# A change to a kernel

A Trainium2 kernel in raw Bass. Each change is traced through the code before it is run; then its result is given, and at the end why.

## The inputs

From the reference program:

~~~python
kernel_name = 'mk_adj_ffn_d4_adj_r2_1f68c5'
~~~

The reference program's inputs, by name, type and shape:

~~~text
x: float32 [1354, 256]
adj: float32 [1354, 1354]
L0_gnn_W_stack: float32 [2, 256, 512]
L0_ffn_Wr0: float32 [256, 4]
L0_ffn_W1_0: float32 [4, 256, 1024]
L0_ffn_b1_0: float32 [4, 1024]
L0_ffn_W2_0: float32 [4, 1024, 256]
L0_ffn_b2_0: float32 [4, 256]
L0_ffn_Wr1: float32 [256, 8]
L0_ffn_W1_1: float32 [8, 256, 1024]
L0_ffn_b1_1: float32 [8, 1024]
L0_ffn_W2_1: float32 [8, 1024, 256]
L0_ffn_b2_1: float32 [8, 256]
L1_gnn_W: float32 [256, 256]
L1_gnn_U: float32 [256, 256]
L1_ffn_ln_scale: float32 [256]
L1_ffn_ln_bias: float32 [256]
L1_ffn_shared_in_w: float32 [1024, 256]
L1_ffn_shared_out_w: float32 [256, 512]
L1_ffn_shared_out_b: float32 [256]
L1_ffn_expert_in_w: float32 [1024, 256]
L1_ffn_expert_out_weight: float32 [8, 256, 512]
L1_ffn_expert_out_bias: float32 [8, 256]
L1_ffn_group_gate_w: float32 [2, 256]
L1_ffn_expert_gate_w: float32 [8, 256]
L1_ffn_group_bias: float32 [2]
L1_ffn_expert_bias: float32 [8]
L2_gnn_W: float32 [256]
L2_ffn_gate_Wk: float32 [256, 256]
L2_ffn_gate_bk: float32 [256]
L2_ffn_expert_queries: float32 [8, 256]
L2_ffn_Wqkv: float32 [8, 768, 256]
L2_ffn_bqkv: float32 [8, 768]
L2_ffn_Wo: float32 [8, 256, 256]
L2_ffn_bo: float32 [8, 256]
L2_ffn_g1: float32 [8, 256]
L2_ffn_be1: float32 [8, 256]
L2_ffn_W1: float32 [8, 1024, 256]
L2_ffn_bf1: float32 [8, 1024]
L2_ffn_W2: float32 [8, 256, 1024]
L2_ffn_bf2: float32 [8, 256]
L2_ffn_g2: float32 [8, 256]
L2_ffn_be2: float32 [8, 256]
L3_gnn_W: float32 [256, 256]
L3_ffn_Wg: float32 [256, 8]
L3_ffn_W1: float32 [8, 256, 256]
L3_ffn_b1: float32 [8, 256]
L3_ffn_W2: float32 [8, 256, 256]
L3_ffn_b2: float32 [8, 256]
L3_ffn_gamma: float32 [8, 256]
L3_ffn_beta: float32 [8, 256]
~~~

## The kernel

This version passes the check below. Parts that the changes do not touch are left out, as marked.

~~~python
from contextlib import ExitStack
import numpy as np
import concourse.bass as bass
from concourse import mybir
F32 = mybir.dt.float32
F32R = mybir.dt.float32r
BF16 = mybir.dt.bfloat16
ALU = mybir.AluOpType
ACT = mybir.ActivationFunctionType
AX_X = mybir.AxisListType.X
P = 128
N = 1354
D = 256
KD = D // P
NB = -(-N // P)
NP = NB * P
CH = 3
CW = -(-N // CH)
NT = CH * CW
TG = [(0, 4), (4, 4), (8, 3)]
KCH = [(0, 512), (512, 512), (1024, N - 1024)]
BANK = 512
# ... lines 23 to 27 left out
class Pool:
    def __init__(self, nc, ctx, tag):
        self.nc, self.ctx, self.tag = nc, ctx, tag
    def sb(self, name, shape, dt=F32):
        return self.ctx.enter_context(self.nc.sbuf_tensor(f"{self.tag}_{name}", shape, dt))
    def ps(self, name, shape, dt=F32):
        return self.ctx.enter_context(self.nc.psum_tensor(f"{self.tag}_{name}", shape, dt))
    def sem(self, name):
        return self.ctx.enter_context(self.nc.semaphore(f"{self.tag}_{name}"))
def slab(nc, s, name, width):
    at = -(-nc.sbuf_base // 32) * 32
# ... lines 39 to 42 left out
    at = slab(nc, s, name, shape[1] * shape[2])
    return [nc.alloc_sbuf_tensor_at(f"{s.tag}_{name}_{kind}", shape, dt, offset=at) for kind, dt in
            (("whole", F32), ("low", F32R))]
def chain(eng, sem, count=0):
    n = [count]
    def link(instruction):
        n[0] += 1
        instruction.then_inc(sem, 1)
        eng.wait_ge(sem, n[0])
    return link
# ... lines 53 to 63 left out
        block = ctx.enter_context(nc.Block())
        @block.sync
        def _(sync):
            sync.dma_start(g.x[:], x.rearrange("(b p) d -> p b d", p=P)).then_inc(x_loaded, 16)
            sync.wait_ge(blanked, 1)
            sync.dma_start(g.source_dram[N:N + 1, :], g.blank[0:1, :]).then_inc(g.filled, 16)
            for half in range(HID // D):
                sync.dma_start(g.hidden_dram[N:N + 1, half * D:(half + 1) * D], g.blank[0:1, :]).then_inc(g.filled, 16)
            sync.dma_start(g.made_dram[0:PADS, :].rearrange("(t p) d -> p t d", p=P),
                           g.blank[:].unsqueeze(1).to_broadcast([P, TILES_MAX, D])).then_inc(g.filled, 16)
            sync.wait_ge(x_loaded, 16)
# ... lines 75 to 96 left out
        stats = s.sb("stats", [P, NB, 6])
        mean_var = s.sb("mean_var", [P, NB, 2])
# ... lines 99 to 101 left out
        v_step, std_done, normed = s.sem("v_step"), s.sem("std_done"), s.sem("normed")
# ... lines 103 to 105 left out
        block = ctx.enter_context(nc.Block())
        if early is not None:
            @block.sync
            def _(sync):
                early(sync)
# ... lines 111 to 157 left out
        self.tiles = [s.sb(f"{name}{i}", [P, KD, dram.shape[1]]) for i, dram in enumerate(drams)]
        self.loaded = s.sem(f"{name}_loaded")
# ... lines 160 to 162 left out
def stage_project(nc, g, tag, src_t, w_dram, feature_major, token_major, adjacency=False, held=None, split=False):
    cols = w_dram.shape[1]
    tiles = [(c0 + j * P, target, j) for c0, target in feature_major for j in range(KD)]
    with ExitStack() as ctx:
        s = Pool(nc, ctx, tag)
        w, w_loaded, count = held or (s.sb("w", [P, KD, cols]), s.sem("w_loaded"), 16)
        wide = [s.ps(f"wide{i}", [P, CH, BANK]) for i in range(2)]
        row = [s.ps(f"row{i}", [P, BANK]) for i in range(2)]
        pads_zero = s.sem("pads_zero")
        wide_full, row_full = s.sem("wide_full"), s.sem("row_full")
        wide_read_act, wide_read_dve = s.sem("wide_read_act"), s.sem("wide_read_dve")
        row_read_act, row_read_dve = s.sem("row_read_act"), s.sem("row_read_dve")
        block = ctx.enter_context(nc.Block())
        @block.sync
        def _(sync):
            if held is None:
                sync.dma_start(w[:], w_dram.rearrange("(k p) o -> p k o", p=P)).then_inc(w_loaded, 16)
        @block.gpsimd
        def _(pool):
            if adjacency:
                load_adjacency(g, pool)
            blank = [each for _, target in feature_major for each in (target if split else [target])]
            for each in blank:
                nc.gpsimd.memset(each[:, :, NT:NP].bitcast(F32), 0.0).then_inc(pads_zero, 1)
            pool.wait_ge(pads_zero, len(blank))
# ... lines 188 to 247 left out
def stage_graph_attention(nc, g, tag, q_t, k_t, v, finish, masked_rows=None, high=None):
    with ExitStack() as ctx:
# ... lines 250 to 262 left out
        inv = s.sb("inv", [P, NB])
# ... lines 264 to 267 left out
        scores_full, turned_full, out_full = s.sem("scores_full"), s.sem("turned_full"), s.sem("out_full")
        max_done, exp_done, e_pad = s.sem("max_done"), s.sem("exp_done"), s.sem("e_pad")
        e_t_done, finished, v_step = s.sem("e_t_done"), s.sem("finished"), s.sem("v_step")
# ... lines 271 to 276 left out
        block = ctx.enter_context(nc.Block())
        if masked_rows is not None:
            @block.sync
            def _(sync):
                for b in range(NB):
                    if b >= 2:
                        sync.wait_ge(max_done, b - 1)
                    sync.dma_start(rows[b % 2][:], masked_rows[b * P:(b + 1) * P, 0:N]).then_inc(rows_loaded[b % 2], 16)
# ... lines 285 to 375 left out
        def _(dve):
# ... lines 377 to 393 left out
            def e_low(b, c):
                t0, n = TG[c]
# ... lines 396 to 423 left out
def gat_layers(nc, g, w_stack, held):
    layers = w_stack.shape[0]
    for layer in range(layers):
        with ExitStack() as ctx:
            s = Pool(nc, ctx, f"gat{layer}")
            wh_t, ws_t = ([s.sb(f"{n}_{kind}", [P, KD, NP], F32R) for kind in ("high", "low")] for n in ("wh_t", "ws_t"))
            wh = [s.sb(f"wh_{kind}", [P, NB, D], F32R) for kind in ("high", "low")]
            stage_project(nc, g, f"gat{layer}p", g.xn_t, w_stack[layer], [(0, wh_t), (D, ws_t)], (0, wh),
                          adjacency=layer == 0, held=(held.tiles[layer], held.loaded, 16 * layers), split=True)
            last_layer = layer == layers - 1
            def finish(link, b, out, inv, scratch):
                link(nc.vector.scalar_tensor_tensor(out=scratch[:], in0=out, scalar=inv, in1=g.xn[:, b, :],
                                                    op0=ALU.mult, op1=ALU.add))
                leaky = nc.vector.scalar_tensor_tensor(out=g.xn[:, b, :], in0=scratch[:], scalar=0.01, in1=scratch[:],
                                                       op0=ALU.mult, op1=ALU.max)
                if not last_layer:
                    return leaky
                link(leaky)
                return nc.vector.tensor_tensor(g.x[:, b, :], g.x[:, b, :], g.xn[:, b, :], ALU.add)
            stage_graph_attention(nc, g, f"gat{layer}a", wh_t, ws_t, wh, finish,
                                  high=(wh_t[0], ws_t[0], wh[0]))
        if not last_layer:
            stage_norm(nc, g, f"gat{layer}t", g.xn, None, g.xn_t)
def masked_attention(nc, g, w, u, adj, held):
    with ExitStack() as ctx:
# ... lines 449 to 453 left out
        def finish(link, b, out, inv, scratch):
            return nc.vector.scalar_tensor_tensor(out=g.x[:, b, :], in0=out, scalar=inv, in1=g.x[:, b, :],
                                                  op0=ALU.mult, op1=ALU.add)
# ... lines 457 to 488 left out
def divide_by_sum(link, nc, values, col, width, eps=None):
# ... lines 490 to 499 left out
    for _ in steps:
        pass
def stage_route(nc, g, tag, src_t, width, rule, weights, mask, held, keys=None):
    with ExitStack() as ctx:
        s = Pool(nc, ctx, tag)
        w, w_loaded, bias_all, loads_of = held
# ... lines 506 to 508 left out
        ps = s.ps("ps", [P, NB, width])
        full, v_step = s.sem("full"), s.sem("v_step")
# ... lines 511 to 519 left out
        block = ctx.enter_context(nc.Block())
        @block.tensor
        def _(pe):
            pe.wait_ge(w_loaded, 16 * loads)
# ... lines 524 to 539 left out
        def _(act):
            if keys is not None:
                act.wait_ge(fold_full, 1)
                nc.scalar.activation(folded[:], fold[:], ACT.Copy).then_inc(fold_read, 1)
            act.wait_ge(exp_asked, 1)
            nc.scalar.activation(weights_view, weights_view, ACT.Exp).then_inc(exp_done, 1)
        @block.vector
        def _(dve):
            link = chain(dve, v_step)
            if keys is not None:
                dve.wait_ge(w_loaded, 16 * loads)
# ... lines 551 to 553 left out
            if rule == "grouped":
                dve.wait_ge(w_loaded, 16 * loads)
# ... lines 556 to 574 left out
            scale = D ** -0.5 if rule == "keys" else 1.0
# ... lines 576 to 593 left out
def stage_spread(nc, g, tag, coefficients, width, table_dram, acc, add, mask=None, mask_dram=None):
    with ExitStack() as ctx:
# ... lines 596 to 601 left out
        row = [s.ps(f"row{i}", [P, BANK]) for i in range(2)]
        loaded, turned_full, turned_read = s.sem("loaded"), s.sem("turned_full"), s.sem("turned_read")
        row_full, row_read, stored = s.sem("row_full"), s.sem("row_read"), s.sem("stored")
        block = ctx.enter_context(nc.Block())
        @block.sync
        def _(sync):
            sync.dma_start(table[:], table_dram).then_inc(loaded, 16)
            if mask is not None:
                sync.wait_ge(turned_read, 2 * CH)
                sync.dma_start(mask_dram[0:width, :], mask_sb[:, 0:NT]).then_inc(stored, 16)
                sync.wait_ge(stored, 16)
        @block.tensor
        def _(pe):
# ... lines 615 to 622 left out
            pe.wait_ge(loaded, 16)
            for b in range(NB):
                if b >= 2:
                    pe.wait_ge(row_read, b - 1)
                nc.tensor.matmul(row[b % 2][:, 0:D], turned_sb[:, b * P:(b + 1) * P], table[:], start=True, stop=True)\
                    .then_inc(row_full, 1)
        @block.scalar
        def _(act):
            n_read = 0
            for src, into, sb in ((coefficients, turned, turned_sb), (mask, mask_ps, mask_sb)):
                if src is None:
                    continue
                for c, (b0, n) in enumerate(TG):
                    n_read += 1
                    act.wait_ge(turned_full, n_read)
                    nc.scalar.activation(sb[:, b0 * P:(b0 + n) * P], into[:, c, 0:n * P], ACT.Copy).then_inc(turned_read, 1)
        @block.vector
        def _(dve):
            for b in range(NB):
                dve.wait_ge(row_full, b + 1)
                if add:
                    nc.vector.tensor_tensor(acc[:, b, :], row[b % 2][:, 0:D], acc[:, b, :], ALU.add).then_inc(row_read, 1)
                else:
                    nc.vector.tensor_copy(acc[:, b, :], row[b % 2][:, 0:D]).then_inc(row_read, 1)
def stage_aggregate(nc, g, tag, values, width, finish, rows=None, gain=None, gain_loaded=None):
    with ExitStack() as ctx:
        s = Pool(nc, ctx, tag)
        high, low = (s.sb(n, [P, NB, width], F32R) for n in ("high", "low"))
        wide = s.sb("wide", [P, 2, NB, P], F32R)
        out = [s.ps(f"out{i}", [P, BANK]) for i in range(4)]
        scaled, high_done, low_done, wide_done = (s.sem(n) for n in ("scaled", "high_done", "low_done", "wide_done"))
        out_full, out_read = s.sem("out_full"), s.sem("out_read")
        block = ctx.enter_context(nc.Block())
        @block.scalar
        def _(act):
            def widen(b):
                if b == 0:
                    act.wait_ge(g.adj_loaded, 16 * g.adj_loads)
                if b >= 2:
                    act.wait_ge(out_full, b - 1)
                nc.scalar.activation(wide[:, b % 2, :, :], g.adj_t[:, :, b * P:(b + 1) * P], ACT.Copy).then_inc(wide_done, 1)
            for c, (b0, n) in enumerate(TG):
                if rows is not None:
                    act.wait_ge(scaled, c + 1)
                nc.scalar.activation(high[:, b0:b0 + n, :], values[:, b0:b0 + n, :], ACT.Copy).then_inc(high_done, 1)
# ... lines 668 to 672 left out
        def _(dve):
            def scale(c):
                b0, n = TG[c]
                nc.vector.tensor_tensor(values[:, b0:b0 + n, :], rows[:, b0:b0 + n, :],
                                        gain[:].unsqueeze(1).to_broadcast([P, n, width]), ALU.mult).then_inc(scaled, 1)
            if rows is not None:
                dve.wait_ge(gain_loaded, 16)
                scale(0)
            for c, (b0, n) in enumerate(TG):
                if rows is not None and c + 1 < len(TG):
                    scale(c + 1)
                dve.wait_ge(high_done, c + 1)
                nc.vector.tensor_tensor(low[:, b0:b0 + n, :], values[:, b0:b0 + n, :], high[:, b0:b0 + n, :], ALU.subtract)\
                    .then_inc(low_done, 1)
            for b in range(NB):
                dve.wait_ge(out_full, b + 1)
                finish(b, out[b % 4][:, 0:width]).then_inc(out_read, 1)
        @block.tensor
        def _(pe):
            for b in range(NB):
                pe.wait_ge(wide_done, b + 1)
                if b >= 4:
                    pe.wait_ge(out_read, b - 3)
                for t in range(NB):
                    if b == 0:
                        pe.wait_ge(low_done, t // 4 + 1)
                    for part in (high, low):
                        last = nc.tensor.matmul(out[b % 4][:, 0:width], wide[:, b % 2, t, :], part[:, t, :],
                                                start=(t == 0 and part is high), stop=(t == NB - 1 and part is low))
                last.then_inc(out_full, 1)
def aggregate_only(nc, g, a):
    with ExitStack() as ctx:
        s = Pool(nc, ctx, "agg")
        hidden = s.sb("hidden", [P, NB, D])
        def finish(b, out):
            return nc.vector.tensor_tensor(g.x[:, b, :], out, g.x[:, b, :], ALU.add)
        stage_aggregate(nc, g, "agga", hidden, D, finish, g.xn, g.gain, g.gain_loaded)
TINY = 1e-10
ARTANH_TOP = 1.0 - 1e-7
# ... lines 712 to 739 stand in the diff
    def hand(instruction):
        n[0] += 1
        instruction.then_inc(own, 1)
    def take():
# ... lines 744 to 906 stand in the diff
def stage_gated_hidden(nc, g, tag, src_t, held, h, sorting):
    full = N // P
    with ExitStack() as ctx:
        s = Pool(nc, ctx, tag)
        sort = Sorting(nc, g, s, *sorting)
        w, w_loaded = held.w_in, held.w_in_loaded
        gate = [s.sb(f"gate{i}", [P, NT]) for i in range(2)]
        h_rows = s.sb("h_rows", [P, 3, HID])
        wide = [s.ps(f"wide{i}", [P, CH, BANK]) for i in range(2)]
        pad, a_full, b_full, gate_done, h_done = (s.sem("pad"), s.sem("a_full"), s.sem("b_full"), s.sem("gate_done"),
                                                  s.sem("h_done"))
        rows_full, row_gate_done, rows_done = s.sem("rows_full"), s.sem("row_gate_done"), s.sem("rows_done")
        kept = [s.sem(f"kept{k}") for k in range(3)]
        block = ctx.enter_context(nc.Block())
        @block.sync
        def _(sync):
            for b in range(NB):
                n = rows_of(b)
                sync.wait_ge(rows_done, b + 1)
                sync.dma_start(g.hidden_dram[b * P:b * P + n, :], h_rows[0:n, b % 3, :]).then_inc(kept[b % 3], 16)
            for k in range(3):
                sync.wait_ge(kept[k], 16 * ((NB + 2 - k) // 3))
            sort.rows_kept(sync, None)
        @block.gpsimd
        def _(pool):
            sort.constants(pool)
            nc.gpsimd.memset(h[:, :, NT:NP], 0.0).then_inc(pad, 1)
            pool.wait_ge(pad, 1)
        @block.tensor
        def _(pe):
            sort.pe_logits(pe)
            pe.wait_ge(w_loaded[0], 16)
            for j in range(HT):
                for half, (done, read) in enumerate(((a_full, gate_done), (b_full, h_done))):
                    if j:
                        pe.wait_ge(read, j)
                    for c in range(CH):
                        for k in range(KD):
                            last = nc.tensor.matmul(wide[half][:, c, 0:CW],
# ... lines 946 to 954 left out
            pe.wait_ge(w_loaded[1], 16)
            for b in range(NB):
# ... lines 957 to 963 left out
                for half in range(2):
                    for k in range(KD):
                        last = nc.tensor.matmul(wide[b % 2][:, half, :], src_t[:, k, b * P:(b + 1) * P],
# ... lines 967 to 969 left out
        def _(act):
            sort.act_exp(act)
            for j in range(HT):
# ... lines 973 to 979 left out
                nc.scalar.activation(gate[j % 2][:].rearrange("p (c n) -> p c n", c=CH), wide[0][:, :, 0:CW], ACT.Silu)\
                    .then_inc(gate_done, 1)
            sort.act_turn(act, 2)
            for b in range(NB):
# ... lines 984 to 988 left out
                nc.scalar.activation(gate[b % 2][:, 0:HID], wide[b % 2][:, 0, :], ACT.Silu).then_inc(row_gate_done, 1)
# ... lines 990 to 1009 left out
def stage_routed_tiles(nc, g, tag, h, held, plan, bias_dram):
    tiles = plan.tiles
    with ExitStack() as ctx:
# ... lines 1013 to 1017 left out
        row = [s.ps(f"row{i}", [P, BANK]) for i in range(2)]
        spare = [s.ps(f"spare{i}", [P, BANK]) for i in range(4)]
# ... lines 1020 to 1024 left out
        block = ctx.enter_context(nc.Block())
        @block.sync
        def _(sync):
            back.load_table(sync)
            back.load(sync, sent, all_sent)
# ... lines 1030 to 1047 left out
        def _(pe):
# ... lines 1049 to 1081 left out
            back.spread(pe, spare + turned + row, lambda eng: eng.wait_ge(y_done, tiles))
        @block.scalar
        def _(act):
            for i in range(tiles):
                act.wait_ge(turned_full, i + 1)
                if i >= 2:
                    act.wait_ge(done, i - 1)
                nc.scalar.activation(hg_t[:, i % 2, :, :], turned[i % 2][:].rearrange("p (k q) -> p k q", k=HT), ACT.Copy)\
                    .then_inc(turned_read, 1)
        @block.vector
        def _(dve):
            for b in range(NB):
                dve.wait_ge(shared_full, b + 1)
                nc.vector.tensor_tensor(g.x[:, b, :], spare[b % 4][:, 0:D], g.x[:, b, :], ALU.add).then_inc(shared_added, 1)
# ... lines 1096 to 1138 left out
                def _(sync):
                    sync.wait_ge(held.affine_loaded, 16)
                @block.gpsimd
                def _(pool):
                    nc.gpsimd.memset(counts[:, :, experts], 1.0).then_inc(ones, 1)
                    pool.wait_ge(ones, 1)
# ... lines 1145 to 1149 left out
HEADS = 8
HD = D // HEADS
QR = 3 * HD
CHOICES = 2
# ... lines 1154 to 1163 left out
        self.experts, self.tiles, self.width = experts, tiles_for(experts), width
# ... lines 1165 to 1170 left out
def stage_plan(nc, g, tag, weights, mask, plan, coef=None, src=None):
    experts, tiles = plan.experts, plan.tiles
    wide, pairs = (NB + 1) * experts, CHOICES * NB
    unchosen = coef is None
    with ExitStack() as ctx:
# ... lines 1176 to 1185 left out
        sums, end = s.sb("sums", [P, experts, experts]), s.sb("end", [P, experts])
        begin = s.sb("begin", [P, experts])
        place, second, part = (s.sb(n, [P, NB, experts]) for n in ("place", "second", "part"))
# ... lines 1189 to 1194 left out
        spare, token, home = s.sb("spare", [P, tiles]), s.sb("token", [P, tiles]), s.sb("home", [P, tiles])
# ... lines 1196 to 1201 left out
        made, shaped, v_step, rank_full = s.sem("made"), s.sem("shaped"), s.sem("v_step"), s.sem("rank_full")
        hot, marked, found_full, kept = s.sem("hot"), s.sem("marked"), s.sem("found_full"), s.sem("kept")
        turned_full, turned_read = s.sem("turned_full"), s.sem("turned_read")
        block = ctx.enter_context(nc.Block())
        @block.sync
        def _(sync):
            if src is not None:
                full = N // P
                sync.dma_start(g.source_dram[0:full * P, :].rearrange("(b p) d -> p b d", p=P), src[:, 0:full, :])\
                    .then_inc(kept, 16)
                sync.dma_start(g.source_dram[full * P:N, :], src[0:N - full * P, full, :]).then_inc(kept, 16)
                sync.wait_ge(kept, 32)
            sync.wait_ge(g.filled, 16 * FILLS)
# ... lines 1215 to 1257 left out
        def _(act):
            for c, (b0, n) in enumerate(TG):
                act.wait_ge(turned_full, c + 1)
                nc.scalar.activation(plan.coef_t[:, b0 * P:(b0 + n) * P], turned[:, c, 0:n * P], ACT.Copy).then_inc(turned_read, 1)
            act.wait_ge(hot, 1)
            act.wait_ge(v_step, 5)
            nc.scalar.activation(marks[:, :, :, 0, :].rearrange("p c b t -> p (c b) t"),
                                 in_tile[:].rearrange("p c b t -> p (c b) t"), ACT.Copy, scale=one_up[:]).then_inc(marked, 1)
            nc.scalar.activation(marks[:, 1, :, 2, :], in_tile[:, 1, :, :], ACT.Copy).then_inc(marked, 1)
# ... lines 1267 to 1340 left out
    def __init__(self, nc, g, s, plan, src_t, width, rule, weights, mask, coef, held, keys=None):
        self.nc, self.g, self.plan, self.src_t, self.width, self.rule = nc, g, plan, src_t, width, rule
        self.weights, self.mask, self.coef, self.keys = weights, mask, coef, keys
        self.w, self.w_loaded, self.bias_all, self.loads = held
        experts, tiles = plan.experts, plan.tiles
# ... lines 1346 to 1360 left out
        self.sums, self.end = s.sb("sums", [P, experts, experts]), s.sb("end", [P, experts])
        self.begin = s.sb("begin", [P, experts])
        self.place, self.second, self.part = (s.sb(n, [P, NB, experts]) for n in ("place", "second", "part"))
# ... lines 1364 to 1369 left out
        self.spare, self.token, self.home = s.sb("spare", [P, tiles]), s.sb("token", [P, tiles]), s.sb("home", [P, tiles])
# ... lines 1371 to 1377 left out
        self.ps = self.small[:, 0:NB * width].rearrange("p (b e) -> p b e", b=NB)
# ... lines 1379 to 1391 left out
        nc, experts, tiles = self.nc, self.plan.experts, self.plan.tiles
# ... lines 1393 to 1435 left out
        wide = (NB + 1) * experts
# ... lines 1437 to 1466 left out
        values = self.work[3][:, :, 0:4] if self.rule == "grouped" else self.weights[:]
# ... lines 1468 to 1487 left out
        nc, g, width, rule, weights, mask, ps = self.nc, self.g, self.width, self.rule, self.weights, self.mask, self.ps
        w_loaded, loads, bias_all, logits, work, cols = self.w_loaded, self.loads, self.bias_all, self.logits, self.work, self.cols
        r_step, logits_full, exp_asked, exp_done = self.r_step, self.logits_full, self.exp_asked, self.exp_done
        folded = self.folded if self.keys is not None else None
        link = chain(dve, r_step)
# ... lines 1493 to 1537 left out
        experts, tiles, pairs = plan.experts, plan.tiles, CHOICES * NB
        steps, below, number, number_f, places, places_f, one_up = self.steps, self.below, self.number, self.number_f, self.places, self.places_f, self.one_up
        block_of, taken, more, count, needed, sums, end = self.block_of, self.taken, self.more, self.count, self.needed, self.sums, self.end
        begin, place, second, part, last_place, both_places, slot = self.begin, self.place, self.second, self.part, self.last_place, self.both_places, self.slot
        tile_of, spot, in_tile, at_spot, marks, passed, owner_f = self.tile_of, self.spot, self.in_tile, self.at_spot, self.marks, self.passed, self.owner_f
        spare, token, home, pads, pad_f, made, shaped = self.spare, self.token, self.home, self.pads, self.pad_f, self.made, self.shaped
        v_step, rank_full, hot, marked, found_full, rank, found = self.v_step, self.rank_full, self.hot, self.marked, self.found_full, self.rank, self.found
        link = chain(dve, v_step)
# ... lines 1546 to 1595 left out
        link(nc.vector.scalar_tensor_tensor(out=spot[:], in0=tile_of[:], scalar=-float(P), in1=slot[:],
                                            op0=ALU.mult, op1=ALU.add))
# ... lines 1598 to 1609 left out
        for half in (slice(0, NB), slice(NB, pairs)):
# ... lines 1611 to 1649 left out
        link(nc.vector.scalar_tensor_tensor(out=home[:], in0=token[:], scalar=2.0, in1=found[:, 2, :],
                                            op0=ALU.mult, op1=ALU.add))
        yield
        link(nc.vector.scalar_tensor_tensor(out=token[:], in0=spare[:], scalar=float(N + 1), in1=token[:],
                                            op0=ALU.mult, op1=ALU.add))
# ... lines 1655 to 1666 left out
def take(steps, count, marker=None):
    n = 0
    for at in steps:
        if at is not None and at == marker:
            return
        n += 1
        if marker is None and n >= count:
            return
# ... lines 1675 to 1683 left out
    held = {}
# ... lines 1685 to 1690 left out
    def __init__(self, nc, g, s, plan, acc, table_dram, add, pads=False, lent=None):
        self.nc, self.g, self.plan, self.acc, self.add = nc, g, plan, acc, add
        self.table_dram, self.pads = table_dram, plan.experts if pads else 0
        self.table, self.with_first = lent or (s.sb("ret_table", [plan.width, D]), s.sb("ret_first", [P, 2, D]))
        self.table_loaded, self.row_full = s.sem("ret_table_loaded"), s.sem("ret_row_full")
# ... lines 1696 to 1702 left out
        for sem, count in zip(sent, counts):
# ... lines 1704 to 1758 left out
    tiles = plan.tiles
# ... lines 1760 to 1770 left out
        wide = [s.ps(f"wide{i}", [P, BANK]) for i in range(4)]
        row = [s.ps(f"row{i}", [P, BANK]) for i in range(2)]
# ... lines 1773 to 1782 left out
        block = ctx.enter_context(nc.Block())
# ... lines 1784 to 1967 left out
KEY_BANKS = 4
# ... lines 1969 to 2018 left out
        def _(pool):
            sort.constants(pool)
# ... lines 2021 to 2150 left out
SMALL = 4
# ... lines 2152 to 2958 left out
        def _(pool):
            pool.sem_clear(range(used[0], used[-1] + 1))
# ... lines 2961 to 2966 left out
        def _(sync):
            full = N // P
            sync.dma_start(out[0:full * P, :].rearrange("(b p) d -> p b d", p=P), g.x[:, 0:full, :]).then_inc(stored, 16)
            sync.dma_start(out[full * P:N, :], g.x[0:N - full * P, full, :]).then_inc(stored, 16)
            sync.wait_ge(stored, 32)
# ... lines 2972 to 3094 left out
~~~

## The check

Each version is built for the chip and then run in the instruction-level simulator with its race detector on. The run must end, and the outputs must be finite and agree with the reference within bounds. A version can fail by a data race, a semaphore race, a deadlock, NaN or inf, wrong values, a read of memory that it has not written, or a refusal by the build. The simulator fills memory that was never written with NaN and refuses most reads of bytes that still belong to an earlier tile. The race detector takes semaphore waits and drains, with what follows from them, as order. Queue order serves between TensorE's matmuls and transposes, except in the row-tile case below; on another engine it does not order a compute instruction's write after an earlier compute instruction's read, whatever the distance. It also counts as data races, when nothing orders them, two engines on one PSUM bank and 32-partition quadrant, reads included; two matmuls from different row tiles of one tiling mode into one bank and quadrant; and two Pool instructions in which different Q7 cores both read or both write the same 16 partitions, the cores being counted from each operand's start partition. A wait on an engine's compute instruction covers its earlier compute instructions. Most reads of SBUF or PSUM bytes last written under another tensor's name are refused, padding included.

## Change 1, to the kernel above

~~~diff
--- before.py
+++ after.py
@@ -712,28 +712,19 @@
 SERIES_BELOW = 0.25
 def hyperbolic(nc, g, a, held):
     with ExitStack() as ctx:
-        s = Pool(nc, ctx, "hyp")
-        mx = s.sb("mx", [P, NB, D + 2])
-        gathered = s.sb("gathered", [P, NB, D + 2])
-        prod = s.sb("prod", [P, NB, D])
-        stage_project(nc, g, "hypw", g.xn_t, a["L3_gnn_W"], [], (0, prod), adjacency=True, held=(held.tiles[0], held.loaded, 16))
-        stage_hyperbolic_values(nc, g, prod, mx)
-        def finish(b, out):
-            return nc.vector.tensor_copy(gathered[:, b, :], out)
-        stage_aggregate(nc, g, "hypa", mx, D + 2, finish)
-        stage_hyperbolic_end(nc, g, gathered)
-def artanh(link, nc, x, log_plus, log_minus, series, square, out):
-    link(nc.vector.tensor_tensor(out, log_plus, log_minus, ALU.subtract))
-    link(nc.vector.tensor_scalar(out, out, 0.5, None, ALU.mult))
+        stage_hyperbolic(nc, g, Pool(nc, ctx, "hyp"), held.tiles[0], held.loaded)
+def series_part(link, nc, x, series, square, keep):
     link(nc.vector.tensor_tensor(square, x, x, ALU.mult))
-    link(nc.vector.tensor_scalar(series, square, 1 / 11, 1 / 9, ALU.mult, ALU.add))
-    for c in (1 / 7, 1 / 5, 1 / 3, 1.0):
-        link(nc.vector.tensor_tensor(series, series, square, ALU.mult))
-        link(nc.vector.tensor_scalar(series, series, c, None, ALU.add))
-    link(nc.vector.tensor_tensor(series, series, x, ALU.mult))
-    link(nc.vector.tensor_tensor(series, series, out, ALU.subtract))
+    link(nc.vector.tensor_scalar(series, square, 1 / 11, None, ALU.mult))
+    for c in (1 / 9, 1 / 7, 1 / 5, 1 / 3):
+        link(nc.vector.scalar_tensor_tensor(out=series, in0=series, scalar=c, in1=square, op0=ALU.add, op1=ALU.mult))
+    link(nc.vector.scalar_tensor_tensor(out=series, in0=series, scalar=1.0, in1=x, op0=ALU.add, op1=ALU.mult))
     link(nc.vector.tensor_scalar(square, x, SERIES_BELOW, None, ALU.is_lt))
     link(nc.vector.tensor_tensor(series, series, square, ALU.mult))
+    link(nc.vector.tensor_scalar(keep, square, -0.5, 0.5, ALU.mult, ALU.add))
+def artanh(link, nc, log_plus, log_minus, series, keep, out):
+    link(nc.vector.tensor_tensor(out, log_plus, log_minus, ALU.subtract))
+    link(nc.vector.tensor_tensor(out, out, keep, ALU.mult))
     link(nc.vector.tensor_tensor(out, out, series, ALU.add))
 def turns(eng, own, other):
     n = [0, 0]
@@ -744,163 +735,213 @@
         n[1] += 1
         eng.wait_ge(other, n[1])
     return hand, take
-def stage_hyperbolic_values(nc, g, prod, values):
-    with ExitStack() as ctx:
-        s = Pool(nc, ctx, "hypv")
-        x_norm, m_norm, clipped, log_plus, log_minus, series, square, at, factor, gamma = (
-            s.sb(n, [P, NB]) for n in ("x_norm", "m_norm", "clipped", "log_plus", "log_minus", "series", "square",
-                                       "at", "factor", "gamma"))
-        squares = s.sb("squares", [P, 3 * NB, D], BF16)
-        v_step, v_turn, a_turn, a_step = s.sem("v_step"), s.sem("v_turn"), s.sem("a_turn"), s.sem("a_step")
-        block = ctx.enter_context(nc.Block())
+X_ON_ACT = 5
+def stage_hyperbolic(nc, g, s, w, w_loaded):
+    prod, r = s.sb("prod", [P, NB, D]), s.sb("r", [P, NB, D])
+    high, low = (s.sb(n, [P, NB, D + 2], F32R) for n in ("high", "low"))
+    wide = s.sb("wide", [P, 3, NB, P], F32R)
+    junk = s.sb("junk", [P, 2 * NB, D], BF16)
+    stats, mean_var = s.sb("stats", [P, NB, 6]), s.sb("mean_var", [P, NB, 2])
+    norms, sums = s.sb("norms", [P, 2, NB]), s.sb("sums", [P, 3, NB])
+    ratio, over_m, clipped, log_plus, log_minus, series, square, keep, at, factor, half, gamma, scale, column = (
+        s.sb(n, [P, NB]) for n in ("ratio", "over_m", "clipped", "log_plus", "log_minus", "series", "square", "keep", "at",
+                                   "factor", "half", "gamma", "scale", "column"))
+    sign, denom, alpha, inv, toward, length, over_n, near, over_y, un, spare = (
+        s.sb(n, [P, NB]) for n in ("sign", "denom", "alpha", "inv", "toward", "length", "over_n", "near", "over_y", "un",
+                                   "spare"))
+    row = [s.ps(f"row{i}", [P, BANK]) for i in range(4)]
+    out = [s.ps(f"out{i}", [P, BANK]) for i in range(4)]
+    row_full, row_copied, row_squared, x_squared, stats_done = (
+        s.sem(n) for n in ("row_full", "row_copied", "row_squared", "x_squared", "stats_done"))
+    wide_done, ones_done, high_done, low_done = (s.sem(n) for n in ("wide_done", "ones_done", "high_done", "low_done"))
+    out_full, out_squared, r_done, r_squared = (s.sem(n) for n in ("out_full", "out_squared", "r_done", "r_squared"))
+    adj_parts = [s.sem(f"adj_part{k}") for k in range(len(TG))]
+    v_step, v_turn, a_turn = s.sem("v_step"), s.sem("v_turn"), s.sem("a_turn")
+    with nc.Block() as block:
+        @block.gpsimd
+        def _(pool):
+            for part, (t0, n) in zip(adj_parts, TG):
+                pool.dma_start(g.adj_t[:, :, t0 * P:(t0 + n) * P],
+                               g.adj_t_dram[:, t0 * P:(t0 + n) * P].rearrange("(b p) q -> p b q", p=P)).then_inc(part, 16)
+            nc.gpsimd.memset(high[:, :, D + 1].bitcast(F32), 1.0).then_inc(ones_done, 1)
+            nc.gpsimd.memset(low[:, :, D + 1].bitcast(F32), 0.0).then_inc(ones_done, 1)
+            for b in range(NB):
+                if b % 4 == 0:
+                    pool.wait_ge(adj_parts[b // 4], 16)
+                if b >= 3:
+                    pool.wait_ge(out_full, b - 2)
+                nc.gpsimd.tensor_copy(wide[:, b % 3, :, :], g.adj_t[:, :, b * P:(b + 1) * P]).then_inc(wide_done, 1)
+        @block.tensor
+        def _(pe):
+            pe.wait_ge(w_loaded, 16)
+            for b in range(NB):
+                if b >= 4:
+                    pe.wait_ge(row_copied, b - 3)
+                    pe.wait_ge(row_squared, b - 3)
+                for k in range(KD):
+                    last = nc.tensor.matmul(row[b % 4][:, 0:D], g.xn_t[:, k, b * P:(b + 1) * P], w[:, k, 0:D],
+                                            start=(k == 0), stop=(k == KD - 1))
+                last.then_inc(row_full, 1)
+            def products(b, t):
+                nc.tensor.matmul(out[b % 4][:, 0:D + 2], wide[:, b % 3, t, :], high[:, t, :], start=(t == 0), stop=False)
+                return nc.tensor.matmul(out[b % 4][:, 0:D + 2], wide[:, b % 3, t, :], low[:, t, :], start=False,
+                                        stop=(t == NB - 1))
+            pe.wait_ge(ones_done, 2)
+            pe.wait_ge(wide_done, 2)
+            for t in range(NB):
+                pe.wait_ge(low_done, t + 1)
+                for b in range(2):
+                    last = products(b, t)
+                    if t == NB - 1:
+                        last.then_inc(out_full, 1)
+            for b in range(2, NB):
+                pe.wait_ge(wide_done, b + 1)
+                if b >= 4:
+                    pe.wait_ge(r_done, b - 3)
+                    pe.wait_ge(out_squared, b - 3)
+                for t in range(NB):
+                    last = products(b, t)
+                last.then_inc(out_full, 1)
         @block.scalar
         def _(act):
             hand, take = turns(act, a_turn, v_turn)
+            def logs():
+                take()
+                nc.scalar.activation(log_plus[:], clipped[:], ACT.Ln, bias=g.one[:])
+                hand(nc.scalar.activation(log_minus[:], clipped[:], ACT.Ln, bias=g.one[:], scale=-1.0))
+            for b in range(X_ON_ACT):
+                nc.scalar.activation(junk[:, NB + b, :], g.xn[:, b, :], ACT.Square, accum_out=norms[:, 0, b:b + 1])\
+                    .then_inc(x_squared, 1)
             for b in range(NB):
-                nc.scalar.activation(squares[:, b, :], g.xn[:, b, :], ACT.Square, accum_out=x_norm[:, b:b + 1])\
-                    .then_inc(a_step, 1)
-                nc.scalar.activation(squares[:, NB + b, :], prod[:, b, :], ACT.Square, accum_out=m_norm[:, b:b + 1])\
-                    .then_inc(a_step, 1)
+                act.wait_ge(row_full, b + 1)
+                nc.scalar.activation(junk[:, b, :], row[b % 4][:, 0:D], ACT.Square, accum_out=norms[:, 1, b:b + 1])\
+                    .then_inc(row_squared, 1)
             take()
-            nc.scalar.activation(m_norm[:], m_norm[:], ACT.Sqrt).then_inc(a_step, 1)
-            act.wait_ge(a_step, 2 * NB + 1)
-            hand(nc.scalar.activation(x_norm[:], x_norm[:], ACT.Sqrt))
-            take()
-            nc.scalar.activation(log_plus[:], clipped[:], ACT.Ln, bias=g.one[:]).then_inc(a_step, 1)
-            act.wait_ge(a_step, 2 * NB + 2)
-            hand(nc.scalar.activation(log_minus[:], clipped[:], ACT.Ln, bias=g.one[:], scale=-1.0))
+            hand(nc.scalar.activation(norms[:], norms[:], ACT.Sqrt))
+            logs()
             take()
             hand(nc.scalar.activation(at[:], at[:], ACT.Tanh))
             take()
+            for t in range(NB):
+                nc.scalar.activation(high[:, t, 0:D], prod[:, t, :], ACT.Copy, scale=scale[:, t:t + 1]).then_inc(high_done, 1)
+            nc.scalar.activation(spare[:, 0:1], g.one[:], ACT.Sqrt)
             for b in range(NB):
-                nc.scalar.activation(squares[:, 2 * NB + b, :], prod[:, b, :], ACT.Square,
-                                     accum_out=square[:, b:b + 1]).then_inc(a_step, 1)
+                act.wait_ge(out_full, b + 1)
+                nc.scalar.activation(junk[:, b, :], out[b % 4][:, 0:D], ACT.Square, accum_out=sums[:, 1, b:b + 1])\
+                    .then_inc(out_squared, 1)
+                act.wait_ge(r_done, b + 1)
+                nc.scalar.activation(junk[:, NB + b, :], r[:, b, :], ACT.Square, accum_out=sums[:, 2, b:b + 1])\
+                    .then_inc(r_squared, 1)
+            act.wait_ge(out_squared, NB)
+            act.wait_ge(r_squared, NB)
+            take()
+            hand(nc.scalar.activation(sums[:], sums[:], ACT.Sqrt))
+            logs()
+            take()
+            hand(nc.scalar.activation(at[:], at[:], ACT.Tanh))
+            logs()
+            take()
+            hand(nc.scalar.activation(at[:], un[:], ACT.Tanh))
         @block.vector
         def _(dve):
             link = chain(dve, v_step)
             hand, take = turns(dve, v_turn, a_turn)
-            dve.wait_ge(a_step, 2 * NB)
-            link(nc.vector.tensor_scalar(x_norm[:], x_norm[:], TINY * TINY, None, ALU.max))
-            hand(nc.vector.tensor_scalar(m_norm[:], m_norm[:], TINY * TINY, None, ALU.max))
+            x_norm, m_norm = norms[:, 0, :], norms[:, 1, :]
+            rest = slice(X_ON_ACT, NB)
+            for b in range(NB):
+                if b < NB - X_ON_ACT:
+                    nc.vector.bn_stats(stats[:, X_ON_ACT + b, :], g.xn[:, X_ON_ACT + b, :]).then_inc(stats_done, 1)
+                if b == NB - X_ON_ACT + 1:
+                    dve.wait_ge(stats_done, NB - X_ON_ACT)
+                    for c in range(X_ON_ACT, NB):
+                        nc.vector.bn_aggr(mean_var[:, c, :], stats[:, c, :]).then_inc(stats_done, 1)
+                if b == NB - 2:
+                    dve.wait_ge(stats_done, 2 * (NB - X_ON_ACT))
+                    link(nc.vector.tensor_tensor(x_norm[:, rest], mean_var[:, rest, 0], mean_var[:, rest, 0], ALU.mult))
+                    link(nc.vector.tensor_tensor(x_norm[:, rest], x_norm[:, rest], mean_var[:, rest, 1], ALU.add))
+                    link(nc.vector.tensor_scalar(x_norm[:, rest], x_norm[:, rest], float(D), None, ALU.mult))
+                dve.wait_ge(row_full, b + 1)
+                nc.vector.tensor_copy(prod[:, b, :], row[b % 4][:, 0:D]).then_inc(row_copied, 1)
+            dve.wait_ge(x_squared, X_ON_ACT)
+            dve.wait_ge(row_squared, NB)
+            hand(nc.vector.tensor_scalar(norms[:], norms[:], TINY * TINY, None, ALU.max))
             take()
-            link(nc.vector.reciprocal(factor[:], x_norm[:]))
-            link(nc.vector.tensor_tensor(factor[:], factor[:], m_norm[:], ALU.mult))
-            hand(nc.vector.tensor_scalar(clipped[:], x_norm[:], ARTANH_TOP, None, ALU.min))
+            nc.vector.tensor_scalar(clipped[:], x_norm, ARTANH_TOP, None, ALU.min).then_inc(v_turn, 1)
+            link(nc.vector.reciprocal(ratio[:], x_norm))
+            link(nc.vector.tensor_tensor(ratio[:], ratio[:], m_norm, ALU.mult))
+            dve.wait_ge(v_turn, 2)
+            series_part(link, nc, clipped[:], series[:], square[:], keep[:])
             take()
-            artanh(link, nc, clipped[:], log_plus[:], log_minus[:], series[:], square[:], at[:])
-            hand(nc.vector.tensor_tensor(at[:], at[:], factor[:], ALU.mult))
+            artanh(link, nc, log_plus[:], log_minus[:], series[:], keep[:], at[:])
+            nc.vector.tensor_tensor(at[:], at[:], ratio[:], ALU.mult).then_inc(v_turn, 1)
+            link(nc.vector.reciprocal(over_m[:], m_norm))
+            link(nc.vector.tensor_scalar(half[:], m_norm, TINY, None, ALU.is_gt))
+            link(nc.vector.tensor_tensor(over_m[:], over_m[:], half[:], ALU.mult))
             take()
-            link(nc.vector.reciprocal(factor[:], m_norm[:]))
-            link(nc.vector.tensor_tensor(factor[:], factor[:], at[:], ALU.mult))
-            link(nc.vector.tensor_scalar(series[:], m_norm[:], TINY, None, ALU.is_gt))
-            link(nc.vector.tensor_tensor(factor[:], factor[:], series[:], ALU.mult))
-            for b in range(NB - 1):
-                link(nc.vector.tensor_scalar(prod[:, b, :], prod[:, b, :], factor[:, b:b + 1], None, ALU.mult))
-            hand(nc.vector.tensor_scalar(prod[:, NB - 1, :], prod[:, NB - 1, :], factor[:, NB - 1:NB], None, ALU.mult))
-            dve.wait_ge(a_step, 3 * NB + 2)
-            link(nc.vector.tensor_scalar(gamma[:], square[:], -1.0, 1.0, ALU.mult, ALU.add))
-            link(nc.vector.reciprocal(gamma[:], gamma[:]))
-            link(nc.vector.tensor_scalar(gamma[:], gamma[:], 2.0, 1e-15, ALU.mult, ALU.max))
+            link(nc.vector.tensor_tensor(factor[:], at[:], over_m[:], ALU.mult))
+            link(nc.vector.tensor_tensor(half[:], factor[:], m_norm, ALU.mult))
+            link(nc.vector.scalar_tensor_tensor(out=half[:], in0=half[:], scalar=-0.5, in1=half[:], op0=ALU.mult, op1=ALU.mult))
+            link(nc.vector.tensor_scalar(half[:], half[:], 0.5, None, ALU.add))
+            link(nc.vector.reciprocal(gamma[:], half[:]))
+            nc.vector.scalar_tensor_tensor(out=scale[:], in0=gamma[:], scalar=1e-15, in1=factor[:], op0=ALU.max,
+                                           op1=ALU.mult).then_inc(v_turn, 1)
+            link(nc.vector.tensor_scalar(column[:], gamma[:], 1e-15, -1.0, ALU.max, ALU.add))
+            link(nc.vector.tensor_copy(high[:, :, D], column[:]))
+            link(nc.vector.tensor_tensor(low[:, :, D], column[:], high[:, :, D], ALU.subtract))
+            for t in range(NB):
+                dve.wait_ge(high_done, t + 1)
+                nc.vector.scalar_tensor_tensor(out=low[:, t, 0:D], in0=prod[:, t, :], scalar=scale[:, t:t + 1],
+                                               in1=high[:, t, 0:D], op0=ALU.mult, op1=ALU.subtract).then_inc(low_done, 1)
             for b in range(NB):
-                link(nc.vector.tensor_scalar(values[:, b, 0:D], prod[:, b, :], gamma[:, b:b + 1], None, ALU.mult))
-            link(nc.vector.tensor_scalar(values[:, :, D], gamma[:], -1.0, None, ALU.add))
-            link(nc.vector.memset(values[:, :, D + 1], 1.0))
-def stage_hyperbolic_end(nc, g, gathered):
-    with ExitStack() as ctx:
-        s = Pool(nc, ctx, "hype")
-        inv, sq, root, n, clipped, log_plus, log_minus, series, square, at, factor, scale = (
-            s.sb(nm, [P, NB]) for nm in ("inv", "sq", "root", "n", "clipped", "log_plus", "log_minus", "series",
-                                         "square", "at", "factor", "scale"))
-        squares = s.sb("squares", [P, 2 * NB, D], BF16)
-        r = s.sb("r", [P, NB, D])
-        v_step, v_turn, a_turn, a_step = s.sem("v_step"), s.sem("v_turn"), s.sem("a_turn"), s.sem("a_step")
-        denom, alpha = gathered[:, :, D], gathered[:, :, D + 1]
-        block = ctx.enter_context(nc.Block())
-        @block.scalar
-        def _(act):
-            hand, take = turns(act, a_turn, v_turn)
+                dve.wait_ge(out_full, b + 1)
+                got = out[b % 4]
+                link(nc.vector.tensor_scalar(sign[:, b:b + 1], got[:, D:D + 1], 0.0, 2.0, ALU.is_ge, ALU.mult))
+                link(nc.vector.tensor_scalar(sign[:, b:b + 1], sign[:, b:b + 1], -1.0, None, ALU.add))
+                link(nc.vector.tensor_scalar(denom[:, b:b + 1], got[:, D:D + 1], sign[:, b:b + 1], TINY, ALU.mult, ALU.max))
+                link(nc.vector.tensor_copy(alpha[:, b:b + 1], got[:, D + 1:D + 2]))
+                nc.vector.tensor_scalar(r[:, b, :], got[:, 0:D], sign[:, b:b + 1], 0.0, ALU.mult, ALU.max).then_inc(r_done, 1)
+            link(nc.vector.reciprocal(inv[:], denom[:]))
+            dve.wait_ge(out_squared, NB)
+            link(nc.vector.scalar_tensor_tensor(out=toward[:], in0=sums[:, 1, :], scalar=-1.0, in1=inv[:], op0=ALU.mult,
+                                                op1=ALU.mult))
+            link(nc.vector.tensor_tensor(toward[:], toward[:], inv[:], ALU.mult))
+            hand(nc.vector.tensor_scalar(sums[:, 0, :], toward[:], 1.0, TINY, ALU.add, ALU.max))
             take()
+            link(nc.vector.tensor_scalar(factor[:], sums[:, 0, :], 1.0, None, ALU.add))
+            link(nc.vector.reciprocal(factor[:], factor[:]))
+            link(nc.vector.tensor_tensor(inv[:], inv[:], factor[:], ALU.mult))
+            link(nc.vector.tensor_tensor(length[:], sums[:, 1, :], inv[:], ALU.mult))
+            nc.vector.tensor_scalar(clipped[:], length[:], TINY, ARTANH_TOP, ALU.max, ALU.min).then_inc(v_turn, 1)
+            link(nc.vector.tensor_scalar(over_n[:], length[:], TINY, None, ALU.max))
+            link(nc.vector.reciprocal(over_n[:], over_n[:]))
+            dve.wait_ge(v_turn, 6)
+            series_part(link, nc, clipped[:], series[:], square[:], keep[:])
+            take()
+            artanh(link, nc, log_plus[:], log_minus[:], series[:], keep[:], at[:])
+            nc.vector.tensor_tensor(at[:], at[:], alpha[:], ALU.mult).then_inc(v_turn, 1)
+            link(nc.vector.tensor_tensor(near[:], length[:], over_n[:], ALU.mult))
+            link(nc.vector.tensor_tensor(inv[:], inv[:], over_n[:], ALU.mult))
+            take()
+            link(nc.vector.tensor_tensor(near[:], near[:], at[:], ALU.mult))
+            nc.vector.tensor_scalar(clipped[:], near[:], TINY, ARTANH_TOP, ALU.max, ALU.min).then_inc(v_turn, 1)
+            link(nc.vector.tensor_tensor(inv[:], inv[:], at[:], ALU.mult))
+            link(nc.vector.tensor_scalar(over_y[:], near[:], TINY, None, ALU.max))
+            link(nc.vector.reciprocal(over_y[:], over_y[:]))
+            link(nc.vector.tensor_tensor(inv[:], inv[:], over_y[:], ALU.mult))
+            dve.wait_ge(v_turn, 8)
+            series_part(link, nc, clipped[:], series[:], square[:], keep[:])
+            take()
+            artanh(link, nc, log_plus[:], log_minus[:], series[:], keep[:], half[:])
+            link(nc.vector.tensor_tensor(scale[:], inv[:], half[:], ALU.mult))
+            link(nc.vector.tensor_tensor(un[:], scale[:], sums[:, 2, :], ALU.mult))
+            hand(nc.vector.tensor_scalar(un[:], un[:], TINY, None, ALU.max))
+            dve.wait_ge(v_turn, 9)
+            link(nc.vector.reciprocal(over_y[:], un[:]))
+            link(nc.vector.tensor_tensor(scale[:], scale[:], over_y[:], ALU.mult))
+            take()
+            link(nc.vector.tensor_tensor(scale[:], scale[:], at[:], ALU.mult))
             for b in range(NB):
-                last = nc.scalar.activation(squares[:, b, :], gathered[:, b, 0:D], ACT.Square, scale=inv[:, b:b + 1],
-                                            accum_out=sq[:, b:b + 1])
-                if b < NB - 1:
-                    last.then_inc(a_step, 1)
-            hand(last)
-            for col in (root, n):
-                take()
-                hand(nc.scalar.activation(col[:], col[:], ACT.Sqrt))
-            def logs():
-                take()
-                nc.scalar.activation(log_plus[:], clipped[:], ACT.Ln, bias=g.one[:]).then_inc(a_step, 1)
-                hand(nc.scalar.activation(log_minus[:], clipped[:], ACT.Ln, bias=g.one[:], scale=-1.0))
-            logs()
-            take()
-            hand(nc.scalar.activation(at[:], at[:], ACT.Tanh))
-            take()
-            hand(nc.scalar.activation(root[:], root[:], ACT.Sqrt))
-            logs()
-            take()
-            for b in range(NB):
-                nc.scalar.activation(r[:, b, :], gathered[:, b, 0:D], ACT.Relu, scale=scale[:, b:b + 1])\
-                    .then_inc(a_step, 1)
-            act.wait_ge(a_step, NB - 1 + 2 + NB)
-            for b in range(NB):
-                last = nc.scalar.activation(squares[:, NB + b, :], r[:, b, :], ACT.Square, accum_out=sq[:, b:b + 1])
-                if b < NB - 1:
-                    last.then_inc(a_step, 1)
-            hand(last)
-            take()
-            nc.scalar.activation(root[:], sq[:], ACT.Sqrt).then_inc(a_step, 1)
-            act.wait_ge(a_step, 3 * NB + 1)
-            hand(nc.scalar.activation(at[:], root[:], ACT.Tanh))
-        @block.vector
-        def _(dve):
-            link = chain(dve, v_step)
-            hand, take = turns(dve, v_turn, a_turn)
-            link(nc.vector.tensor_scalar(sq[:], denom, 0.0, None, ALU.is_ge))
-            link(nc.vector.tensor_scalar(sq[:], sq[:], 2.0, -1.0, ALU.mult, ALU.add))
-            link(nc.vector.tensor_tensor(inv[:], denom, sq[:], ALU.mult))
-            link(nc.vector.tensor_scalar(inv[:], inv[:], TINY, None, ALU.max))
-            link(nc.vector.tensor_tensor(inv[:], inv[:], sq[:], ALU.mult))
-            hand(nc.vector.reciprocal(inv[:], inv[:]))
-            take()
-            dve.wait_ge(a_step, NB - 1)
-            link(nc.vector.tensor_scalar(root[:], sq[:], -1.0, 1.0, ALU.mult, ALU.add))
-            hand(nc.vector.tensor_scalar(root[:], root[:], TINY, None, ALU.max))
-            take()
-            link(nc.vector.tensor_scalar(root[:], root[:], 1.0, None, ALU.add))
-            link(nc.vector.reciprocal(factor[:], root[:]))
-            link(nc.vector.tensor_tensor(sq[:], sq[:], factor[:], ALU.mult))
-            link(nc.vector.tensor_tensor(sq[:], sq[:], factor[:], ALU.mult))
-            hand(nc.vector.tensor_scalar(n[:], sq[:], TINY * TINY, None, ALU.max))
-            take()
-            hand(nc.vector.tensor_scalar(clipped[:], n[:], ARTANH_TOP, None, ALU.min))
-            take()
-            artanh(link, nc, clipped[:], log_plus[:], log_minus[:], series[:], square[:], at[:])
-            hand(nc.vector.tensor_tensor(at[:], at[:], alpha, ALU.mult))
-            take()
-            link(nc.vector.reciprocal(n[:], n[:]))
-            link(nc.vector.tensor_tensor(at[:], at[:], n[:], ALU.mult))
-            link(nc.vector.tensor_tensor(factor[:], factor[:], at[:], ALU.mult))
-            link(nc.vector.tensor_tensor(root[:], sq[:], at[:], ALU.mult))
-            link(nc.vector.tensor_tensor(root[:], root[:], at[:], ALU.mult))
-            hand(nc.vector.tensor_scalar(root[:], root[:], TINY * TINY, None, ALU.max))
-            take()
-            hand(nc.vector.tensor_scalar(clipped[:], root[:], ARTANH_TOP, None, ALU.min))
-            take()
-            artanh(link, nc, clipped[:], log_plus[:], log_minus[:], series[:], square[:], at[:])
-            link(nc.vector.reciprocal(root[:], root[:]))
-            link(nc.vector.tensor_tensor(at[:], at[:], root[:], ALU.mult))
-            link(nc.vector.tensor_tensor(scale[:], factor[:], at[:], ALU.mult))
-            hand(nc.vector.tensor_tensor(scale[:], scale[:], inv[:], ALU.mult))
-            take()
-            dve.wait_ge(a_step, 3 * NB)
-            hand(nc.vector.tensor_scalar(sq[:], sq[:], TINY * TINY, None, ALU.max))
-            take()
-            link(nc.vector.reciprocal(root[:], root[:]))
-            link(nc.vector.tensor_tensor(at[:], at[:], root[:], ALU.mult))
-            for b in range(NB):
-                link(nc.vector.scalar_tensor_tensor(out=g.x[:, b, :], in0=r[:, b, :], scalar=at[:, b:b + 1],
+                link(nc.vector.scalar_tensor_tensor(out=g.x[:, b, :], in0=r[:, b, :], scalar=scale[:, b:b + 1],
                                                     in1=g.x[:, b, :], op0=ALU.mult, op1=ALU.add))
 HID = 512
 HT = HID // P
~~~

### Trace

1. The diff in order.
 - `hyperbolic`: the three stages and the tensors `mx`, `gathered`, `prod` become one call of `stage_hyperbolic`.
 - `artanh` is split into `series_part` (`series`, `square`, `keep`) and a shorter `artanh`.
 - `stage_hyperbolic_values` and `stage_hyperbolic_end` go, with their semaphores and blocks.
 - New tensors in SBUF: `prod`, `r`, `high`, `low`, `wide` (3 slots), `junk`, statistics and small columns.
 - New PSUM: `row0..3` and `out0..3`, each `[P, BANK]` fp32.
 - Pool: three adjacency DMAs on `adj_parts`, two memsets, `wide` copies.
 - PE: projection into `row`, then aggregation into `out`.
 - ACT and DVE: norms, logs, tanh, splitting, evacuation and the end computation, joined by `v_turn`, `a_turn` and per-block semaphores.

2. `artanh` arithmetic. The old form is series·mask + (1−mask)·0.5·(log difference). The new `keep` is `square * -0.5 + 0.5`, which is 0.5 or 0, and `series` is already masked. The Horner loop gives (((s/11 + 1/9)s + 1/7)s + ...)s, then (+1)·x. The values agree. Each step goes through `link`, so reads follow completed writes.

3. Do the turn counts match? DVE increments of `v_turn`: norms max 1, `clipped` 2, `at*ratio` 3, `scale` 4, `sums[:, 0]` 5, `clipped` 6, `at*alpha` 7, `clipped` 8, `un` 9. Its own waits on 2, 6, 8 and 9 match these. ACT takes: Sqrt 1, logs 2, Tanh 3, `high` 4, Sqrt 5, logs 6, Tanh 7, logs 8, Tanh 9. ACT hands: 1 Sqrt, 2 logs, 3 Tanh, 4 Sqrt, 5 logs, 6 Tanh, 7 logs, 8 Tanh, and DVE takes them in that sequence. The handshake closes with no off-by-one.

4. Statistics on DVE. With NB = 11 and X_ON_ACT = 5, `bn_stats` runs for b = 0..5 and fills blocks 5..10. At b = 7 the wait is `stats_done >= 6`. Six `bn_aggr` follow, and at b = 9 the wait is 12. The columns `rest` of `x_norm` are then (mean² + var)·256, linked. Columns 0..4 come from ACT, and `x_squared >= 5` plus `row_squared >= 11` stand before the `norms` max. Every byte of `norms` is written before it is read.

5. PSUM size. `BANK = 512` fp32 is 2 KiB, one whole bank, so `row` and `out` take 4 + 4 = 8 banks. That is the PSUM limit exactly, with each tensor in its own bank. The matmul output is 256 or 258 columns, inside a bank.

6. The projection loop. PE at b signals `row_full` = b+1 on the last matmul. The consumers are:
 - ACT: `act.wait_ge(row_full, b + 1)`, then `activation(junk[:, b, :], row[b % 4][:, 0:D], ACT.Square, ...)` with `row_squared`.
 - DVE: `dve.wait_ge(row_full, b + 1)`, then `tensor_copy(prod[:, b, :], row[b % 4][:, 0:D])` with `row_copied`.

 PE returns to a bank at b = 4 after `row_copied >= 1` and `row_squared >= 1`, so PE's write is ordered against both readers. Is either reader ordered against the other? In this loop ACT waits on no DVE semaphore, and DVE waits on no ACT one. The first link between them is `dve.wait_ge(row_squared, NB)`, after DVE's last copy. For b = 0 both are released by `row_full` = 1 and read bank `row0`, all four quadrants. For b = 5 both read `row1` after `row_full` = 6; for b = 10, `row2` after 11. Nothing orders the pair within any trip.

7. Does it matter that both only read? The Trainium skill's PSUM page states that any two of the three engines on one bank and quadrant at once raise `PSUM_COLLISION`, a ScalarE read with a VectorE read included. The check counts this pair as a data race, reads included. The suspicion therefore stands for blocks 0..10 whatever the timing, since the order is missing in the semaphores.

8. The aggregation loop has the same shape. ACT waits `out_full >= b+1` and squares `out[b % 4][:, 0:D]`; it waits on `r_done` only after issuing that read. DVE waits `out_full >= b+1` and reads columns D, D+1 and 0:D of the same bank in four instructions. It waits on `out_squared` only after the loop. At b = 0 both may be in `out0` together, so this is a second unordered pair.

9. Pool and adjacency. Copy b waits for `adj_parts[b // 4]` at b = 0, 4 and 8, matching TG starts 0, 4, 8. For b >= 3 it waits `out_full >= b - 2`, the block that last read slot b % 3. PE at b = 3 needs `wide_done` 4, which needs `out_full` 1, already reachable after the first two blocks. No cycle appears. The definition of `g.adj_t_dram` is in left-out lines.

10. `high` and `low`. ACT writes `high[:, t, 0:D]`, DVE column D, Pool column D+1. PE waits `ones_done >= 2` and `low_done >= t + 1`. DVE's `low` write waits `high_done >= t + 1` and follows its linked column-D writes. All 258 columns are covered before the matmul. The memsets use an F32 bitcast of the F32R tensor, as the kernel's other padding memsets do.

11. Reuse elsewhere. `junk` rows are rewritten only after `take` on `v_turn` 1, which follows both square counts. The Sqrt over `sums` comes after `out_squared` and `r_squared` reach NB and after DVE's linked read of `sums[:, 1]`. `spare` is written once and never read. These close.

12. Weighing. Arithmetic, counts and handshake hold. The ACT and DVE reads of one `row` bank on the same `row_full` value are unordered from the first block, and the `out` banks repeat it. The forecast is a reported data race of the PSUM-bank kind, met in the projection loop.

Verdict before the run: it fails with a data race (chance of passing: 6 in 100).

### Result

The version failed with a data race.

~~~text
PsumBankConflict: PSUM bank conflict (core 0): Activation READ(hyp_row0) and the earlier DVE READ(hyp_row0) both use PSUM bank 0, partitions 0-31, and nothing orders them: the earlier instruction is DVE instruction #3020 and engine Activation is only synchronized with DVE instructions through #3018.
Prior Instruction I-47193 : DVE TensorCopy wait:S[hyp_row_full]>=1 out=[dt.float32@hyp_prod_set:[[2816, 128], [1, 256]]] in=[dt.float32@hyp_row0_set:[[512, 128], [1, 256]]]  update:S[hyp_row_copied]++1
Current Instruction I-47090 : ACT Activation wait:S[hyp_row_full]>=1 out=[dt.bfloat16@hyp_junk_set:[[5632, 128], [1, 256]], dt.float32@hyp_norms_set+11:[[22, 128], [1, 1]]] in=[dt.float32@hyp_row0_set:[[512, 128], [1, 256]], 0, 1, 0] func=ActivationFunctionType.Square  update:S[hyp_row_squared]++1
~~~

## Trying a fix

Step 6 found it: ACT I-47090 squares `hyp_row0` and DVE I-47093's place is taken by the copy I-47193, both released by `hyp_row_full` >= 1, and ACT is synchronized only through DVE #3018, not #3020. Step 8's `out` pair needs the same order: ACT after DVE.

~~~diff
--- before.py
+++ after.py
@@ -815,4 +815,5 @@
             for b in range(NB):
                 act.wait_ge(row_full, b + 1)
+                act.wait_ge(row_copied, b + 1)
                 nc.scalar.activation(junk[:, b, :], row[b % 4][:, 0:D], ACT.Square, accum_out=norms[:, 1, b:b + 1])\
                     .then_inc(row_squared, 1)
@@ -828,7 +829,7 @@
             for b in range(NB):
                 act.wait_ge(out_full, b + 1)
+                act.wait_ge(r_done, b + 1)
                 nc.scalar.activation(junk[:, b, :], out[b % 4][:, 0:D], ACT.Square, accum_out=sums[:, 1, b:b + 1])\
                     .then_inc(out_squared, 1)
-                act.wait_ge(r_done, b + 1)
                 nc.scalar.activation(junk[:, NB + b, :], r[:, b, :], ACT.Square, accum_out=sums[:, 2, b:b + 1])\
                     .then_inc(r_squared, 1)
~~~

ACT now squares a `row` bank only after `row_copied` reaches b + 1, and an `out` bank only after `r_done`, which stands on DVE's last read of that bank. PE still waits for both readers before reuse, so DVE's next visit follows ACT's read. DVE waits on nothing from ACT inside either loop, so no cycle forms. What remains is risk from left-out lines, such as the adjacency tensor, and a second fault not yet reached. Chance of passing: 84 in 100.

The patched version passed the check.

The run confirms that both added orders together leave nothing for the check to report; neither edit ran alone, and the patched version was not run on a chip. This cures the fault. It gives up the overlap of ACT's square with DVE's reads of the same block, in both loops. The try's "DVE I-47093's place" is wrong: the message has no I-47093, and the DVE copy is I-47193. "DVE waits on nothing from ACT" holds for direct waits only.

## Why change 1 failed

The deciding rule, that two engines on one PSUM bank and quadrant conflict even when both read, stands in the check and the Trainium skill's PSUM page. PE's waits on both readers order its next matmul into the bank, and with it the reads of the next fill, but never the two readers of one fill against each other.

Before the change the squares did not touch PSUM: `stage_hyperbolic_values` read `prod` and `stage_hyperbolic_end` read `gathered`, both in SBUF, and in the printed lines of `stage_aggregate` only DVE's `finish` read `out`.

A chip would be harmed if the reads overlap: that page measured ScalarE and VectorE reads raising `PSUM_COLLISION`, with mostly wrong data for the colliding readers. This kernel on a chip: not run.

The trace in hindsight. Steps 6 and 7 decided it. The second pair, step 8's `out` banks, is not named by the message, and no run tested it alone; the patched version orders it too.

Step 1 is false in "the three stages": the old `hyperbolic` called four, `stage_project`, `stage_hyperbolic_values`, `stage_aggregate` and `stage_hyperbolic_end`.

Step 6 is false in "The first link between them is `dve.wait_ge(row_squared, NB)`": `dve.wait_ge(x_squared, X_ON_ACT)` stands before it, and PE's `row_squared` waits already carry ACT's progress to DVE through `row_full` from b = 4. Neither orders the pair within a trip.

Step 9 left the definition of `g.adj_t_dram` open, since its lines are left out; the patched version passed with those lines untouched, so the use did not fail there.

Step 10 is too wide in "as the kernel's other padding memsets do": the one in `stage_project` has the bitcast, but `nc.gpsimd.memset(h[:, :, NT:NP], 0.0)` in `stage_gated_hidden` has none. The fault does not turn on it.

To carry over. When a change lets ScalarE and VectorE both access one PSUM bank and 32-partition quadrant, even only to read, check that the waits order the two against each other, since a shared "full" semaphore and PE's waits on both leave them free to meet there within one fill.
